# A change to a kernel

A Trainium2 kernel in Tile. Each change is traced through the code before it is run; then its result is given, and at the end why.

## The kernel

This version passes the check below. Lines that stand in the diff are not repeated here, as marked.

~~~python
from contextlib import ExitStack
import concourse.bass as bass
import concourse.tile as tile
from concourse import mybir
from concourse.bass import ts
# ... lines 6 to 11 stand in the diff
PSUM = bass.MemoryType.PSUM
P = 128
# ... lines 14 to 20 stand in the diff
    tc: tile.TileContext,
    x: bass.AP,
    gru_wT: bass.AP,
    gru_b: bass.AP,
    fus_wT: bass.AP,
    fus_b: bass.AP,
    gamma: bass.AP,
    beta: bass.AP,
    fc_wT: bass.AP,
    ffn_ln_w: bass.AP,
    ffn_ln_b: bass.AP,
    proj_wT: bass.AP,
    out: bass.AP,
):
    nc = tc.nc
    B, S, H = x.shape
    L = gru_wT.shape[0]
    F = fc_wT.shape[1]
# ... lines 39 to 371 stand in the diff
    import concourse.tile as _tile
    from concourse.bass_utils import run_bass_kernel_spmd as _run
    L = 4
    def cols(v):
        return v.reshape(-1, P).T
    x = _np.asarray(inputs["x"])
    cond = _np.asarray(inputs["cond_1024"])[:L]
    laid = {
        "x": x,
        "gru_wT": _np.asarray(inputs["ctx_1024"])[:L].transpose(0, 2, 1),
        "gru_b": cond.reshape(L, -1, P).transpose(2, 0, 1),
        "fus_wT": _np.asarray(inputs["L0_xcond_fusion_W"]).T,
        "fus_b": _np.asarray(inputs["L0_xcond_fusion_b"]).reshape(1, -1),
        "gamma": cols(_np.asarray(inputs["L0_xcond_ln_gamma"])),
        "beta": cols(_np.asarray(inputs["L0_xcond_ln_beta"])),
        "fc_wT": _np.asarray(inputs["L0_ffn_W_fc"]).T,
        "ffn_ln_w": cols(_np.asarray(inputs["L0_ffn_ln_w"])),
        "ffn_ln_b": cols(_np.asarray(inputs["L0_ffn_ln_b"])),
        "proj_wT": _np.asarray(inputs["L0_ffn_W_proj"]).T,
    }
    nc = _bacc.Bacc("TRN2", target_bir_lowering=False, num_devices=1)
    arrays, args = {}, []
    for name, a in laid.items():
        a = _np.ascontiguousarray(a)
        arrays[f"in_{name}_dram"] = a
        args.append(
            nc.dram_tensor(f"in_{name}_dram", a.shape, mybir.dt.from_np(a.dtype), kind="ExternalInput").ap()
        )
    args.append(nc.dram_tensor("out_0_dram", x.shape, F32, kind="ExternalOutput").ap())
    with _tile.TileContext(nc) as tc:
        kernel_body(tc, *args)
    r = _run(nc, [arrays], core_ids=[0])
    return r.results[0]["out_0_dram"]
~~~

## The check

Each version is built for the chip and then run in the instruction-level simulator with its race detector on. The run must end, and the outputs must be finite and agree with the reference within bounds. A version can fail by a data race, a semaphore race, a deadlock, NaN or inf, wrong values, a read of memory that it has not written, or a refusal by the build. The simulator fills memory that was never written with NaN and refuses most reads of bytes that still belong to an earlier tile. Tile gives a tile its slot at its first write; tiles of one tag take their slots in the order in which the code first writes them, while other ready work may be reordered; a deadlock over slots is found when the kernel is built.

## Change 1, to the kernel above

~~~diff
--- before.py
+++ after.py
@@ -6,6 +6,7 @@
 from concourse.masks import make_identity
 from concourse._compat import with_exitstack
 F32 = mybir.dt.float32
+F32R = mybir.dt.float32r
 AF = mybir.ActivationFunctionType
 ALU = mybir.AluOpType
 AX = mybir.AxisListType
@@ -14,7 +15,6 @@
 LN_EPS = 1e-5
 Q_EPS = 1e-6
 CLAMP_LO = 1e-8
-CLAMP_HI = 1.0 - 1e-8
 @with_exitstack
 def kernel_body(
     ctx: ExitStack,
@@ -39,333 +39,449 @@
     NC_ = H // P
     NT = S // P
     NF = F // P
-    NQ = F // 512
+    HF = F // 2
     const = ctx.enter_context(tc.tile_pool(name="const", bufs=1))
-    xpool = ctx.enter_context(tc.tile_pool(name="xres", bufs=1))
-    wpool = ctx.enter_context(tc.tile_pool(name="wts", bufs=1))
-    tokp = ctx.enter_context(tc.tile_pool(name="tok", bufs=8))
-    small = ctx.enter_context(tc.tile_pool(name="small", bufs=8))
-    xres = [xpool.tile([P, NT, H], F32, tag=f"x{b}", name=f"x{b}") for b in range(B)]
-    gw = [wpool.tile([P, NC_, H], F32, tag=f"w{l}", name=f"gw{l}") for l in range(L)]
-    def load_x(b):
-        nc.sync.dma_start(out=xres[b], in_=x[b].rearrange("(t p) d -> p t d", p=P))
-    def load_gw(l):
-        nc.scalar.dma_start(out=gw[l], in_=gru_wT[l].rearrange("(c p) h -> p c h", p=P))
+    wp = ctx.enter_context(tc.tile_pool(name="w", bufs=3))
+    rawp = ctx.enter_context(tc.tile_pool(name="raw", bufs=2))
+    hlp = ctx.enter_context(tc.tile_pool(name="hl", bufs=25))
+    hp = ctx.enter_context(tc.tile_pool(name="h", bufs=9))
+    zp = ctx.enter_context(tc.tile_pool(name="z", bufs=11))
+    tokp = ctx.enter_context(tc.tile_pool(name="tok", bufs=10))
+    gp = ctx.enter_context(tc.tile_pool(name="gate", bufs=6))
+    xp = ctx.enter_context(tc.tile_pool(name="x", bufs=5))
+    small = ctx.enter_context(tc.tile_pool(name="small", bufs=6))
+    dram = ctx.enter_context(tc.tile_pool(name="dram", bufs=1, space=bass.MemoryType.DRAM))
+    ps_u = ctx.enter_context(tc.tile_pool(name="ps_u", bufs=2, space=PSUM))
+    ps_t = ctx.enter_context(tc.tile_pool(name="ps_t", bufs=4, space=PSUM))
+    ps_f = ctx.enter_context(tc.tile_pool(name="ps_f", bufs=2, space=PSUM))
+    def wtile(name, shape=(P, 2, NC_, H)):
+        return wp.tile(list(shape), F32R, tag="w", name=name)
+    def raw_tile(name, dt=F32):
+        return rawp.tile([P, NC_, H], dt, tag="raw", name=name)
+    def hl_tile(name):
+        return hlp.tile([P, 512], F32R, tag="hl", name=name)
+    def h_tile(name):
+        return hp.tile([P, 512], F32, tag="h", name=name)
+    def z_tile(name):
+        return zp.tile([P, 512], F32, tag="z", name=name)
+    def tok_tile(name):
+        return tokp.tile([P, 512], F32, tag="tok", name=name)
+    def gate_tile(name):
+        return gp.tile([P, 512], F32, tag="gate", name=name)
+    def x_tile(name):
+        return xp.tile([P, 512], F32, tag="x", name=name)
+    def ps(pool, tag, name):
+        return pool.tile([P, 512], F32, tag=tag, name=name)
     gb = const.tile([P, L, NC_], F32, name="gb")
     gam = const.tile([P, NC_], F32, name="gam")
     bet = const.tile([P, NC_], F32, name="bet")
     fb = const.tile([P, H], F32, name="fb")
     lnw = const.tile([P, NF], F32, name="lnw")
     lnb = const.tile([P, NF], F32, name="lnb")
-    load_x(0)
-    load_gw(0)
-    nc.scalar.dma_start(out=gb, in_=gru_b)
-    nc.scalar.dma_start(out=gam, in_=gamma)
-    nc.scalar.dma_start(out=bet, in_=beta)
-    load_x(1)
-    for l in range(1, L):
-        load_gw(l)
-    nc.scalar.dma_start(out=fb, in_=fus_b.broadcast_to([P, H]))
-    nc.scalar.dma_start(out=lnw, in_=ffn_ln_w)
-    nc.scalar.dma_start(out=lnb, in_=ffn_ln_b)
+    cst = const.tile([P, H], F32, name="cst")
     ident = const.tile([P, P], F32, name="ident")
+    ones = const.tile([P, P], F32, name="ones")
+    meanf = const.tile([P, P], F32, name="meanf")
+    mhalf = const.tile([P, NT], F32, name="mhalf")
+    x1 = dram.tile([B, NT, P, H], F32, name="x1")
+    gws = dram.tile([L + 2, P, 2 * NC_ * H], F32, name="gws")
+    fcs = dram.tile([NC_, P, F], F32, name="fcs")
+    pws = dram.tile([NF // 4, P, 4 * H], F32, name="pws")
+    def w_src(i):
+        src = gru_wT[i] if i < L else fus_wT[(i - L) * H : (i - L + 1) * H, :]
+        return src.rearrange("(c p) h -> p c h", p=P)
+    def first_weights(i):
+        raw = raw_tile(f"raw{i}")
+        nc.sync.dma_start(out=raw, in_=w_src(i))
+        acc = None
+        if i > 0:
+            acc = gate_tile(f"wb{i}")
+            nc.vector.tensor_scalar(acc, raw[:, 0, :], bet[:, 0:1], None, ALU.mult)
+            for c in range(1, NC_):
+                nc.vector.scalar_tensor_tensor(
+                    acc, raw[:, c, :], bet[:, c : c + 1], acc, ALU.mult, ALU.add
+                )
+            for c in range(NC_):
+                nc.vector.tensor_scalar(raw[:, c, :], raw[:, c, :], gam[:, c : c + 1], None, ALU.mult)
+        w = wtile(f"w0_{i}")
+        for c in range(NC_):
+            nc.scalar.copy(w[:, 0, c, :], raw[:, c, :])
+            nc.vector.tensor_tensor(
+                w[:, 1, c, :], raw[:, c, :], w[:, 0, c, :].bitcast(F32), ALU.subtract
+            )
+        nc.sync.dma_start(out=gws[i], in_=w.bitcast(F32).rearrange("p a c h -> p (a c h)"))
+        if 0 < i < L:
+            pb = ps(ps_f, "pf", f"pb{i}")
+            for o in range(NC_):
+                nc.tensor.matmul(
+                    pb[:, o : o + 1], lhsT=acc[:, ts(o, P)], rhs=ones[:, 0:1], start=True, stop=True
+                )
+            nc.vector.tensor_tensor(gb[:, i, :], gb[:, i, :], pb[:, 0:NC_], ALU.add)
+        elif i >= L:
+            pb = ps(ps_f, "pf", f"pb{i}")
+            nc.tensor.matmul(pb, lhsT=ones, rhs=acc, start=True, stop=True)
+            nc.vector.tensor_tensor(fb, fb, pb, ALU.add)
+        return w
+    seen = set()
+    def weights(i, g):
+        if i not in seen:
+            seen.add(i)
+            return first_weights(i)
+        w = wtile(f"w{g}_{i}")
+        nc.sync.dma_start(out=w.bitcast(F32).rearrange("p a c h -> p (a c h)"), in_=gws[i])
+        return w
+    def finish_stats(mv, name):
+        ve = small.tile([P, NT], F32, tag="ve", name=f"ve_{name}")
+        nc.vector.tensor_scalar(ve, mv[:, :, 1], LN_EPS, None, ALU.add)
+        rs = small.tile([P, NT], F32, tag="rs", name=f"rs_{name}")
+        nc.gpsimd.tensor_tensor(rs, ve, mhalf, ALU.pow)
+        nm = small.tile([P, NT], F32, tag="nm", name=f"nm_{name}")
+        nc.vector.scalar_tensor_tensor(nm, mv[:, :, 0], -1.0, rs, ALU.mult, ALU.mult)
+        return nm, rs
+    def norm_tiles(srcs, name):
+        mv = small.tile([P, NT, 2], F32, tag="mv", name=f"mv_{name}")
+        held = []
+        for t in range(NT):
+            src = srcs(t)
+            st = small.tile([P, 6], F32, tag="st", name=f"st_{name}_{t}")
+            nc.vector.bn_stats(st, src)
+            nc.vector.bn_aggr(mv[:, t, :], st)
+            held.append(src)
+        nm, rs = finish_stats(mv, name)
+        toks = []
+        for t in range(NT):
+            tok = tok_tile(f"tok_{name}_{t}")
+            nc.scalar.activation(
+                tok, held[t], AF.Identity, bias=nm[:, t : t + 1], scale=rs[:, t : t + 1]
+            )
+            toks.append(tok)
+        return toks
+    def norm_features(zs, name):
+        def source(t):
+            pt = ps(ps_t, "pt", f"pt_{name}_{t}")
+            for c in range(NC_):
+                nc.tensor.transpose(pt[:, ts(c, P)], zs[c][:, ts(t, P)], ident)
+            return pt
+        return norm_tiles(source, name)
+    def load_x(b, t, src, name):
+        xt = x_tile(name)
+        nc.sync.dma_start(out=xt, in_=src)
+        return xt
+    def norm_x(b, name):
+        return norm_tiles(lambda t: load_x(b, t, x[b, ts(t, P), :], f"x_{name}_{t}"), name)
+    def to_features(toks, name, keep):
+        hi, lo, hs = [], [], []
+        for c in range(NC_):
+            pf = ps(ps_f, "pf", f"pf_{name}_{c}")
+            for t in range(NT):
+                nc.tensor.transpose(pf[:, ts(t, P)], toks[t][:, ts(c, P)], ident)
+            a, b = hl_tile(f"hi_{name}_{c}"), hl_tile(f"lo_{name}_{c}")
+            nc.scalar.copy(a, pf)
+            nc.vector.tensor_tensor(b, pf, a.bitcast(F32), ALU.subtract)
+            hi.append(a)
+            lo.append(b)
+            if keep:
+                h = h_tile(f"h_{name}_{c}")
+                nc.scalar.activation(
+                    h, pf, AF.Identity, bias=bet[:, c : c + 1], scale=gam[:, c : c + 1]
+                )
+                hs.append(h)
+        return hi, lo, hs
+    def gates(w, nhl, l, o, name):
+        hi, lo, _ = nhl
+        u = ps(ps_u, "u", f"u_{name}")
+        ops = [(k, v[c], c) for c in range(NC_) for k, v in ((0, hi), (0, lo), (1, hi))]
+        for i, (k, v, c) in enumerate(ops):
+            nc.tensor.matmul(
+                u, lhsT=w[:, k, c, ts(o, P)], rhs=v, start=(i == 0), stop=(i == len(ops) - 1)
+            )
+        z = z_tile(f"z_{name}")
+        t = gate_tile(f"t_{name}")
+        a = gate_tile(f"a_{name}")
+        nc.scalar.activation(z, u, AF.Sigmoid, bias=gb[:, l, o : o + 1])
+        nc.scalar.activation(t, u, AF.Tanh, bias=gb[:, l, o : o + 1])
+        nc.vector.tensor_scalar(a, z, 1.0, CLAMP_LO, ALU.subtract, ALU.abs_max)
+        nc.vector.tensor_tensor(z, z, t, ALU.mult)
+        return a, z
+    def scan(dst, a, z, backward):
+        d = slice(None, None, -1) if backward else slice(None)
+        nc.vector.tensor_tensor_scan(dst[:, d], a[:, d], z[:, d], 0.0, ALU.mult, ALU.add)
+    state = {}
+    def first_layer(b, w):
+        zf, zb = [], []
+        nhl = state.pop((b, None))
+        for o in range(NC_):
+            a, z = gates(w, nhl, 0, o, f"{b}_0_{o}")
+            f = z_tile(f"zf_{b}_{o}")
+            scan(f, a, z, False)
+            scan(z, a, z, True)
+            zf.append(f)
+            zb.append(z)
+        return [((b, 0), zf, True), ((b, 1), zb, True)]
+    def layer(s, l, w):
+        zs = []
+        nhl = state.pop(s)
+        for o in range(NC_):
+            a, z = gates(w, nhl, l, o, f"{s[0]}{s[1]}_{l}_{o}")
+            scan(z, a, z, s[1] == 1)
+            nc.gpsimd.tensor_tensor(z, z, nhl[2][o], ALU.add)
+            zs.append(z)
+        return [(s, zs, l < L - 1)]
+    def fusion(b, wf):
+        both = [state.pop((b, 0)), state.pop((b, 1))]
+        for t in range(NT):
+            xt = load_x(b, t, x[b, ts(t, P), :], f"xf_{b}_{t}")
+            nc.gpsimd.tensor_tensor(xt, xt, fb, ALU.add)
+            pu = ps(ps_u, "u", f"pu_{b}_{t}")
+            ops = [
+                (v[c], wf[d][:, k, c, :])
+                for d in range(2)
+                for c in range(NC_)
+                for v, k in ((both[d][0], 0), (both[d][0], 1), (both[d][1], 0))
+            ]
+            for i, (v, w) in enumerate(ops):
+                nc.tensor.matmul(
+                    pu, lhsT=v[:, ts(t, P)], rhs=w, start=(i == 0), stop=(i == len(ops) - 1)
+                )
+            nc.vector.tensor_tensor(xt, pu, xt, ALU.add)
+            nc.sync.dma_start(out=x1[b, t], in_=xt)
+        return []
+    def ternary_parts(which):
+        if which == "fc":
+            return [(fc_wT[ts(i, P), :], fcs[i]) for i in range(NC_)]
+        return [
+            (proj_wT[i * 4 * P : (i + 1) * 4 * P, :].rearrange("(k p) h -> p k h", p=P), pws[i])
+            for i in range(NF // 4)
+        ]
+    def flat(ap):
+        return ap.rearrange("p c h -> p (c h)")
+    def as_raw(raw, which):
+        return flat(raw) if which == "fc" else raw
+    sums = {k: const.tile([P, NC_, NC_], F32, name=f"sums_{k}") for k in ("fc", "proj")}
+    halves = {}
+    def absmean(which, i):
+        src, _ = ternary_parts(which)[i]
+        raw = raw_tile(f"am_{which}{i}")
+        nc.sync.dma_start(out=as_raw(raw, which), in_=src)
+        nc.vector.tensor_reduce(sums[which][:, i, :], raw, AX.X, ALU.add, apply_absolute_value=True)
+    def threshold(which):
+        tot = const.tile([P, 1], F32, name=f"tot_{which}")
+        nc.vector.tensor_reduce(tot, sums[which], AX.XY, ALU.add)
+        pth = ps(ps_f, "pf", f"pth_{which}")
+        nc.tensor.matmul(pth[:, 0:1], lhsT=ones, rhs=tot, start=True, stop=True)
+        am = const.tile([P, 1], F32, name=f"absmean_{which}")
+        nc.vector.tensor_scalar(am, pth[:, 0:1], 1.0 / (H * F), Q_EPS, ALU.mult, ALU.add)
+        hi = const.tile([P, 1], F32, name=f"hi_{which}")
+        nc.vector.tensor_scalar(hi, am, 0.5, None, ALU.mult)
+        lo = const.tile([P, 1], F32, name=f"lo_{which}")
+        nc.vector.tensor_scalar(lo, am, -0.5, None, ALU.mult)
+        halves[which] = (hi, lo)
+    def ternary(which, i):
+        src, dst = ternary_parts(which)[i]
+        hi, lo = halves[which]
+        raw = raw_tile(f"tw_{which}{i}")
+        nc.sync.dma_start(out=as_raw(raw, which), in_=src)
+        for c in range(NC_):
+            below = gate_tile(f"below_{which}{i}_{c}")
+            nc.vector.tensor_scalar(below, raw[:, c, :], lo, None, ALU.is_lt)
+            nc.vector.scalar_tensor_tensor(
+                raw[:, c, :], raw[:, c, :], hi, below, ALU.is_gt, ALU.subtract
+            )
+        nc.sync.dma_start(out=dst, in_=flat(raw))
+    side_work = []
+    for which in ("fc", "proj"):
+        side_work += [lambda k=which, i=i: absmean(k, i) for i in range(4)]
+        side_work.append(lambda k=which: threshold(k))
+        side_work += [lambda k=which, i=i: ternary(k, i) for i in range(4)]
+    def block_in(n):
+        toks = norm_tiles(lambda t: load_x(n, t, x1[n, t], f"x1_{n}_{t}"), f"y{n}")
+        return to_features(toks, f"y{n}", False)[:2]
+    class Block:
+        def __init__(self, n):
+            self.n, self.g, self.sum, self.sq, self.po, self.pm = n, {}, None, None, None, None
+        def fc(self, q, y):
+            n = self.n
+            ph = ps(ps_u, "u", f"ph_{n}_{q}")
+            for i, (v, c) in enumerate((v, c) for c in range(NC_) for v in y):
+                nc.tensor.matmul(
+                    ph, lhsT=fcw(c, q), rhs=v[c], start=(i == 0), stop=(i == 2 * NC_ - 1)
+                )
+            g = (z_tile if q % 2 else tok_tile)(f"g_{n}_{q}")
+            nc.scalar.activation(g, ph, AF.Gelu)
+            self.g[q] = g
+            if q == 1:
+                self.sum = h_tile(f"sum_{n}")
+                nc.gpsimd.tensor_tensor(self.sum, self.g[0], g, ALU.add)
+            elif q > 1:
+                nc.gpsimd.tensor_tensor(self.sum, self.sum, g, ALU.add)
+        def mean(self):
+            self.pm = ps(ps_f, "pf", f"pm_{self.n}")
+            nc.tensor.matmul(self.pm, lhsT=meanf, rhs=self.sum, start=True, stop=True)
+        def proj(self, q):
+            n = self.n
+            if q == 0:
+                self.po = [ps(ps_t, "pt", f"po_{n}_{j}") for j in range(NT)]
+            g = self.g.pop(q)
+            nc.vector.tensor_tensor(g, g, self.pm, ALU.subtract)
+            hi, lo = hl_tile(f"gh_{n}_{q}"), hl_tile(f"gl_{n}_{q}")
+            nc.scalar.activation(hi, g, AF.Copy, scale=lnw[:, q : q + 1])
+            nc.vector.scalar_tensor_tensor(
+                lo, g, lnw[:, q : q + 1], hi.bitcast(F32), ALU.mult, ALU.subtract
+            )
+            if q == 0:
+                self.sq = h_tile(f"sq_{n}")
+                nc.scalar.activation(self.sq, g, AF.Square)
+            else:
+                nc.scalar.activation(g, g, AF.Square)
+                nc.vector.tensor_tensor(self.sq, self.sq, g, ALU.add)
+            for i, v in enumerate((hi, lo)):
+                for j in range(NT):
+                    nc.tensor.matmul(
+                        self.po[j], lhsT=v[:, ts(j, P)], rhs=pwt(q),
+                        start=(q == 0 and i == 0), stop=(q == NF - 1 and i == 1),
+                    )
+        def finish(self):
+            n = self.n
+            pq = ps(ps_f, "pf", f"pq_{n}")
+            for j in range(NT):
+                nc.tensor.transpose(pq[:, ts(j, P)], self.sq[:, ts(j, P)], ident)
+            ve = small.tile([P, NT], F32, tag="ve", name=f"vq_{n}")
+            nc.vector.tensor_reduce(ve, pq.rearrange("p (j k) -> p j k", j=NT), AX.X, ALU.add)
+            nc.vector.tensor_scalar(ve, ve, 1.0 / F, LN_EPS, ALU.mult, ALU.add)
+            rs = small.tile([P, NT], F32, tag="rs", name=f"rq_{n}")
+            nc.gpsimd.tensor_tensor(rs, ve, mhalf, ALU.pow)
+            for j in range(NT):
+                xt = gate_tile(f"xo_{n}_{j}")
+                nc.sync.dma_start(out=xt, in_=x1[n, j])
+                nc.gpsimd.tensor_tensor(xt, xt, cst, ALU.add)
+                nc.vector.scalar_tensor_tensor(
+                    xt, self.po[j], rs[:, j : j + 1], xt, ALU.mult, ALU.add
+                )
+                nc.sync.dma_start(out=out[n, ts(j, P), :], in_=xt)
+    fc_half, pw_part = [], []
+    def fcw(c, q):
+        half = NF // 2
+        return fc_half[q // half][:, c, ts(q % half, P)]
+    def pwt(q):
+        for first, t in pw_part:
+            if first <= q < first + t.shape[1]:
+                return t[:, q - first, :]
+    def load_fc(i):
+        w = wtile(f"fc{i}", (P, NC_, HF))
+        for c in range(NC_):
+            nc.sync.dma_start(out=w[:, c, :].bitcast(F32), in_=fcs[c][:, i * HF : (i + 1) * HF])
+        fc_half.append(w)
+    def load_pw():
+        w = wtile("pw0", (P, NF // 2, H))
+        parts = [(0, w, 0), (4, w, 4)]
+        pw_part.append((0, w))
+        for i in range(2):
+            r = raw_tile(f"pw{i + 1}", F32R)
+            pw_part.append((8 + 4 * i, r))
+            parts.append((8 + 4 * i, r, 0))
+        for first, t, at in parts:
+            nc.sync.dma_start(
+                out=t[:, at : at + 4, :].bitcast(F32).rearrange("p k h -> p (k h)"),
+                in_=pws[first // 4],
+            )
+    def proj_bias():
+        acc = h_tile("lnb_acc")
+        nc.vector.tensor_scalar(acc, pwt(0).bitcast(F32), lnb[:, 0:1], None, ALU.mult)
+        for q in range(1, NF):
+            nc.vector.scalar_tensor_tensor(
+                acc, pwt(q).bitcast(F32), lnb[:, q : q + 1], acc, ALU.mult, ALU.add
+            )
+        pc = ps(ps_f, "pf", "pc")
+        nc.tensor.matmul(pc, lhsT=ones, rhs=acc, start=True, stop=True)
+        nc.vector.tensor_copy(cst, pc)
     make_identity(nc, ident)
-    ones = const.tile([P, P], F32, name="ones")
     nc.vector.memset(ones, 1.0)
-    mhalf = const.tile([P, 1], F32, name="mhalf")
+    nc.vector.memset(meanf, 1.0 / F)
     nc.vector.memset(mhalf, -0.5)
-    ngb = const.tile([P, L, NC_], F32, name="ngb")
-    nc.vector.tensor_scalar(ngb, gb, -1.0, None, ALU.mult)
-    def stats(parts, name):
-        st = small.tile([P, NQ, 6], F32, tag="st", name=f"st_{name}")
-        for i, p in enumerate(parts):
-            nc.vector.bn_stats(st[:, i, :], p)
-        mv = small.tile([P, 2], F32, tag="mv", name=f"mv_{name}")
-        nc.vector.bn_aggr(mv, st[:, : len(parts), :].rearrange("p n s -> p (n s)"))
-        ve = small.tile([P, 1], F32, tag="ve", name=f"ve_{name}")
-        nc.vector.tensor_scalar(ve, mv[:, 1:2], LN_EPS, None, ALU.add)
-        rs = small.tile([P, 1], F32, tag="rs", name=f"rs_{name}")
-        nc.gpsimd.tensor_tensor(rs, ve, mhalf, ALU.pow)
-        return mv[:, 0:1], rs
-    def normalise(dst, src, mu_rs):
-        nc.vector.tensor_scalar(dst, src, mu_rs[0], mu_rs[1], ALU.subtract, ALU.mult)
-    def threshold(parts, psum, name):
-        sums = const.tile([P, NC_, NC_], F32, name=f"sums_{name}")
-        for i, p in enumerate(parts):
-            nc.vector.tensor_reduce(
-                sums[:, i, :], p, AX.X, ALU.add, apply_absolute_value=True
-            )
-        tot = const.tile([P, 1], F32, name=f"tot_{name}")
-        nc.vector.tensor_reduce(tot, sums, AX.XY, ALU.add)
-        nc.tensor.matmul(psum, lhsT=ones, rhs=tot, start=True, stop=True)
-        absmean = const.tile([P, 1], F32, name=f"absmean_{name}")
-        nc.vector.tensor_scalar(absmean, psum, 1.0 / (H * F), Q_EPS, ALU.mult, ALU.add)
-        hi = const.tile([P, 1], F32, name=f"hi_{name}")
-        nc.vector.tensor_scalar(hi, absmean, 0.5, None, ALU.mult)
-        lo = const.tile([P, 1], F32, name=f"lo_{name}")
-        nc.vector.tensor_scalar(lo, absmean, -0.5, None, ALU.mult)
-        return hi, lo
-    def ternary(w, below, hi_lo):
-        nc.vector.tensor_scalar(below, w, hi_lo[1], None, ALU.is_lt)
-        nc.vector.scalar_tensor_tensor(w, w, hi_lo[0], below, ALU.is_gt, ALU.subtract)
-    fcw = []
-    with ExitStack() as rec:
-        hp = rec.enter_context(tc.tile_pool(name="h", bufs=6))
-        fusp = rec.enter_context(tc.tile_pool(name="fus", bufs=1))
-        zp = rec.enter_context(tc.tile_pool(name="z", bufs=8))
-        gp = rec.enter_context(tc.tile_pool(name="gate", bufs=2))
-        ps_u = rec.enter_context(tc.tile_pool(name="ps_u", bufs=3, space=PSUM))
-        ps_t = rec.enter_context(tc.tile_pool(name="ps_t", bufs=3, space=PSUM))
-        ps_f = rec.enter_context(tc.tile_pool(name="ps_f", bufs=2, space=PSUM))
-        fw = fusp.tile([P, 2 * NC_, H], F32, name="fw")
-        nc.scalar.dma_start(out=fw, in_=fus_wT.rearrange("(c p) h -> p c h", p=P))
-        for b in range(2, B):
-            load_x(b)
-        def to_features(toks, dst, name, affine):
-            for c in range(NC_):
-                pf = ps_f.tile([P, S], F32, tag="pf", name=f"pf_{name}_{c}")
-                for t in range(NT):
-                    nc.tensor.transpose(pf[:, ts(t, P)], toks[t][:, ts(c, P)], ident)
-                if affine:
-                    nc.scalar.activation(
-                        dst[:, c, :], pf, AF.Identity,
-                        bias=bet[:, c : c + 1], scale=gam[:, c : c + 1],
-                    )
-                else:
-                    nc.scalar.copy(dst[:, c, :], pf)
-        def norm_tiles(source, name):
-            toks, held = [], None
-            for t in range(NT + 1):
-                nxt = None
-                if t < NT:
-                    src = source(t)
-                    nxt = (src, stats([src], f"{name}_{t}"))
-                if held is not None:
-                    tok = tokp.tile([P, H], F32, tag="tok", name=f"tok_{name}_{t}")
-                    normalise(tok, *held)
-                    toks.append(tok)
-                held = nxt
-            return toks
-        def norm_features(zs, name):
-            def source(t):
-                pt = ps_t.tile([P, H], F32, tag="pt", name=f"pt_{name}_{t}")
-                for c in range(NC_):
-                    nc.tensor.transpose(pt[:, ts(c, P)], zs[c][:, ts(t, P)], ident)
-                return pt
-            return norm_tiles(source, name)
-        def gates(h, l, o, name):
-            u = ps_u.tile([P, S], F32, tag="u", name=f"u_{name}")
-            for c in range(NC_):
-                nc.tensor.matmul(
-                    u, lhsT=gw[l][:, c, ts(o, P)], rhs=h[:, c, :],
-                    start=(c == 0), stop=(c == NC_ - 1),
-                )
-            z = zp.tile([P, S], F32, tag="z", name=f"z_{name}")
-            t = gp.tile([P, S], F32, tag="t", name=f"t_{name}")
-            a = gp.tile([P, S], F32, tag="a", name=f"a_{name}")
-            nc.scalar.activation(a, u, AF.Sigmoid, bias=ngb[:, l, o : o + 1], scale=-1.0)
-            nc.scalar.activation(z, u, AF.Sigmoid, bias=gb[:, l, o : o + 1])
-            nc.scalar.activation(t, u, AF.Tanh, bias=gb[:, l, o : o + 1])
-            nc.gpsimd.tensor_scalar(a, a, CLAMP_HI, CLAMP_LO, ALU.min, ALU.max)
-            nc.vector.tensor_tensor(z, z, t, ALU.mult)
-            return a, z
-        def scan(dst, a, z, backward):
-            d = slice(None, None, -1) if backward else slice(None)
-            nc.vector.tensor_tensor_scan(dst[:, d], a[:, d], z[:, d], 0.0, ALU.mult, ALU.add)
-        state = {}
-        xT = {}
-        def first_layer(b):
-            zf, zb = [], []
-            for o in range(NC_):
-                a, z = gates(xT[b], 0, o, f"{b}_0_{o}")
-                f = zp.tile([P, S], F32, tag="z", name=f"zf_{b}_{o}")
-                scan(f, a, z, False)
-                scan(z, a, z, True)
-                zf.append(f)
-                zb.append(z)
-            state[b, 0] = xT.pop(b)
-            return [((b, 0), zf), ((b, 1), zb)]
-        def layer(s, l):
-            zs = []
-            for o in range(NC_):
-                a, z = gates(state[s], l, o, f"{s[0]}{s[1]}_{l}_{o}")
-                scan(z, a, z, s[1] == 1)
-                nc.gpsimd.tensor_tensor(z, z, state[s][:, o, :], ALU.add)
-                zs.append(z)
-            return [(s, zs)]
-        def fusion(b):
-            hs = [state.pop((b, 0)), state.pop((b, 1))]
-            for t in range(NT):
-                xt = xres[b][:, t, :]
-                nc.gpsimd.tensor_tensor(xt, xt, fb, ALU.add)
-                pu = ps_u.tile([P, H], F32, tag="u", name=f"pu_{b}_{t}")
-                for k in range(2 * NC_):
-                    nc.tensor.matmul(
-                        pu, lhsT=hs[k // NC_][:, k % NC_, ts(t, P)], rhs=fw[:, k, :],
-                        start=(k == 0), stop=(k == 2 * NC_ - 1),
-                    )
-                nc.vector.tensor_tensor(xt, pu, xt, ALU.add)
-            return []
-        to_norm, to_turn, count = [], [], [0]
-        def step(item=None):
-            made = item() if item is not None else []
-            count[0] += 1
-            while to_turn:
-                to_turn.pop(0)()
-            while to_norm:
-                key, zs = to_norm.pop(0)
-                name = f"n{count[0]}_{len(to_norm)}"
-                if zs is None:
-                    toks = norm_tiles(lambda t, b=key: xres[b][:, t, :], name)
-                    def turn(b=key, toks=toks, name=name):
-                        xT[b] = hp.tile([P, NC_, S], F32, tag="h", name=f"xT_{b}")
-                        to_features(toks, xT[b], name, False)
-                else:
-                    toks = norm_features(zs, name)
-                    def turn(s=key, toks=toks, name=name):
-                        if s not in state:
-                            state[s] = hp.tile([P, NC_, S], F32, tag="h", name=f"h_{s[0]}{s[1]}")
-                        to_features(toks, state[s], name, True)
-                to_turn.append(turn)
-            to_norm.extend(made)
-        to_norm.append((0, None))
-        step()
-        to_norm.append((1, None))
-        step()
-        for b in range(0, B, 2):
-            if b:
-                to_norm.append((b + 1, None))
-            step(lambda: first_layer(b))
-            if b:
-                step(lambda: fusion(b - 2))
-            step(lambda: first_layer(b + 1))
-            if b:
-                step(lambda: fusion(b - 1))
-            else:
-                step()
-            for l in range(1, L):
-                for s in ((b, 0), (b, 1), (b + 1, 0), (b + 1, 1)):
-                    if l == L - 1 and s == (b + 1, 0) and b + 2 < B:
-                        to_norm.append((b + 2, None))
-                    step(lambda: layer(s, l))
-                if b + 2 >= B:
-                    if l == 1:
-                        load_fc = [0, 1]
-                    else:
-                        load_fc = [l]
-                    for c in load_fc:
-                        w = wpool.tile([P, NQ, 512], F32, tag=f"w{c}", name=f"fcw{c}")
-                        nc.sync.dma_start(
-                            out=w, in_=fc_wT[ts(c, P), :].rearrange("p (q f) -> p q f", q=NQ)
-                        )
-                        fcw.append(w)
-        step()
-        step(lambda: fusion(B - 2))
-        pth = ps_u.tile([P, 512], F32, tag="u", name="pth_fc")
-        hl = threshold(fcw, pth[:, 0:1], "fc")
-        for c in range(NC_):
-            below = hp.tile([P, NQ, 512], F32, tag="h", name=f"below_fc{c}")
-            ternary(fcw[c], below, hl)
-        fusion(B - 1)
-    TB = 2
-    NB = B * S // (TB * P)
-    pwp = ctx.enter_context(tc.tile_pool(name="pw", bufs=1))
-    gpool = ctx.enter_context(tc.tile_pool(name="g", bufs=2 * TB))
-    ypool = ctx.enter_context(tc.tile_pool(name="y", bufs=2))
-    htp = ctx.enter_context(tc.tile_pool(name="ht", bufs=4))
-    ps_h = ctx.enter_context(tc.tile_pool(name="ps_h", bufs=3, space=PSUM))
-    ps_x = ctx.enter_context(tc.tile_pool(name="ps_x", bufs=2, space=PSUM))
-    ps_o = ctx.enter_context(tc.tile_pool(name="ps_o", bufs=3, space=PSUM))
-    NP_ = NF // NC_
-    pw = []
-    for i in range(NC_):
-        w = pwp.tile([P, NP_, H], F32, tag=f"pw{i}", name=f"pw{i}")
-        nc.sync.dma_start(
-            out=w, in_=proj_wT[i * NP_ * P : (i + 1) * NP_ * P, :].rearrange("(k p) h -> p k h", p=P)
-        )
-        pw.append(w)
-    def x_tile(n, j):
-        t = n * TB + j
-        return xres[t // NT][:, t % NT, :]
-    def block_in(n):
-        yT = ypool.tile([P, NC_, TB * P], F32, tag="yT", name=f"yT_{n}")
-        srcs = [x_tile(n, j) for j in range(TB)]
-        found = [stats([s], f"y{n}_{j}") for j, s in enumerate(srcs)]
-        toks = []
-        for j in range(TB):
-            tok = tokp.tile([P, H], F32, tag="tok", name=f"ytok_{n}_{j}")
-            normalise(tok, srcs[j], found[j])
-            toks.append(tok)
-        for c2 in range(NC_ // 2):
-            px = ps_x.tile([P, 2, TB * P], F32, tag="px", name=f"py_{n}_{c2}")
-            for i in range(2):
-                for j in range(TB):
-                    nc.tensor.transpose(
-                        px[:, i, ts(j, P)], toks[j][:, ts(2 * c2 + i, P)], ident
-                    )
-            nc.scalar.copy(yT[:, 2 * c2 : 2 * c2 + 2, :], px)
-        return yT
-    def block_fc(n, yT):
-        gs = []
-        for j in range(TB):
-            g = gpool.tile([P, NQ, 512], F32, tag="g", name=f"g_{n}_{j}")
-            for q in range(NQ):
-                ph = ps_h.tile([P, 512], F32, tag="ph", name=f"ph_{n}_{j}_{q}")
-                for c in range(NC_):
-                    nc.tensor.matmul(
-                        ph, lhsT=yT[:, c, ts(j, P)], rhs=fcw[c][:, q, :],
-                        start=(c == 0), stop=(c == NC_ - 1),
-                    )
-                nc.scalar.activation(g[:, q, :], ph, AF.Gelu)
-            normalise(g, g, stats([g[:, q, :] for q in range(NQ)], f"g{n}_{j}"))
-            gs.append(g)
-        return gs
-    def block_proj(n, gs):
-        po = [ps_o.tile([P, H], F32, tag="po", name=f"po_{n}_{j}") for j in range(TB)]
-        def turned(k):
-            px = ps_x.tile([P, 2, TB * P], F32, tag="px", name=f"px_{n}_{k}")
-            for j in range(TB):
-                nc.tensor.transpose(px[:, 0, ts(j, P)], gs[j][:, k // 4, ts(k % 4, P)], ident)
-            ht = htp.tile([P, TB * P], F32, tag="ht", name=f"ht_{n}_{k}")
-            if k % 2:
-                nc.scalar.activation(
-                    ht, px[:, 0, :], AF.Identity, bias=lnb[:, k : k + 1], scale=lnw[:, k : k + 1]
-                )
-            else:
-                nc.vector.tensor_scalar(
-                    ht, px[:, 0, :], lnw[:, k : k + 1], lnb[:, k : k + 1], ALU.mult, ALU.add
-                )
-            return ht
-        ht = turned(0)
-        for k in range(NF):
-            nxt = turned(k + 1) if k + 1 < NF else None
-            for j in range(TB):
-                nc.tensor.matmul(
-                    po[j], lhsT=ht[:, ts(j, P)], rhs=pw[k // NP_][:, k % NP_, :],
-                    start=(k == 0), stop=(k == NF - 1),
-                )
-            ht = nxt
-        for j in range(TB):
-            t = n * TB + j
-            xt = x_tile(n, j)
-            nc.vector.tensor_tensor(xt, po[j], xt, ALU.add)
-            nc.sync.dma_start(out=out[t // NT, ts(t % NT, P), :], in_=xt)
-    yT = block_in(0)
-    gs = block_fc(0, yT)
-    yT = block_in(1)
-    pth = ps_h.tile([P, 512], F32, tag="ph", name="pth_proj")
-    hl = threshold(pw, pth[:, 0:1], "proj")
-    for w in pw:
-        below = gpool.tile([P, NP_, H], F32, tag="g", name="below_proj")
-        ternary(w, below, hl)
-    for n in range(NB):
-        nxt = None
-        if n + 1 < NB:
-            nxt = block_fc(n + 1, yT)
-        if n + 2 < NB:
-            yT = block_in(n + 2)
-        block_proj(n, gs)
-        gs = nxt
+    to_norm, to_turn, count = [], [], [0]
+    def step(item=None):
+        count[0] += 1
+        turning, to_turn[:] = list(to_turn), []
+        norming, to_norm[:] = list(to_norm), []
+        made = item() if item is not None else []
+        for key, toks, keep, name in turning:
+            state[key] = to_features(toks, name, keep)
+        for i, (key, zs, keep) in enumerate(norming):
+            name = f"n{count[0]}_{i}"
+            toks = norm_x(key[0], name) if zs is None else norm_features(zs, name)
+            to_turn.append((key, toks, keep, name))
+        to_norm.extend(made)
+    to_norm.append(((0, None), None, False))
+    step()
+    nc.sync.dma_start(out=gb, in_=gru_b)
+    w_next = weights(0, 0)
+    nc.sync.dma_start(out=gam, in_=gamma)
+    nc.sync.dma_start(out=bet, in_=beta)
+    nc.sync.dma_start(out=fb, in_=fus_b.broadcast_to([P, H]))
+    nc.sync.dma_start(out=lnw, in_=ffn_ln_w)
+    nc.sync.dma_start(out=lnb, in_=ffn_ln_b)
+    to_norm.append(((1, None), None, False))
+    step()
+    wf = None
+    NG = B // 2
+    for g in range(NG):
+        b = 2 * g
+        w = w_next
+        if g:
+            wf = [weights(L, g), weights(L + 1, g)]
+            to_norm.append(((b + 1, None), None, False))
+        step(lambda: first_layer(b, w))
+        if g:
+            step(lambda: fusion(b - 2, wf))
+        step(lambda: first_layer(b + 1, w))
+        if g:
+            step(lambda: fusion(b - 1, wf))
+        else:
+            step()
+        for l in range(1, L):
+            w = weights(l, g)
+            for s in ((b, 0), (b, 1), (b + 1, 0), (b + 1, 1)):
+                if l == L - 1 and s == (b + 1, 0) and g + 1 < NG:
+                    to_norm.append(((b + 2, None), None, False))
+                step(lambda: layer(s, l, w))
+            if g and side_work:
+                for _ in range(3):
+                    if side_work:
+                        side_work.pop(0)()
+        if g + 1 < NG:
+            w_next = weights(0, g + 1)
+    while side_work:
+        side_work.pop(0)()
+    wf = [weights(L, NG), weights(L + 1, NG)]
+    load_fc(0)
+    step()
+    step(lambda: fusion(B - 2, wf))
+    step(lambda: fusion(B - 1, wf))
+    load_fc(1)
+    load_pw()
+    LAG = 3
+    y = block_in(0)
+    cur = Block(0)
+    for q in range(NF):
+        cur.fc(q, y)
+        if q == 4:
+            proj_bias()
+        if q == 8:
+            y_next = block_in(1)
+    for n in range(B):
+        nxt = Block(n + 1) if n + 1 < B else None
+        y = y_next
+        for q in range(NF + LAG):
+            if q < NF and nxt is not None:
+                nxt.fc(q, y)
+            if q == LAG - 1:
+                cur.mean()
+            if q >= LAG:
+                cur.proj(q - LAG)
+            if q == 6 and n + 2 < B:
+                y_next = block_in(n + 2)
+        cur.finish()
+        cur = nxt
 def kernel(**inputs):
     import numpy as _np
     import concourse.bacc as _bacc
~~~

### Trace

1. The hunks.
- Header: adds `F32R` and drops `CLAMP_HI`.
- Pools: tags `w` 3, `raw` 2, `hl` 25, `h` 9, `z` 11, `tok` 10, `gate` 6, `x` 5. PSUM has `u` 2, `pt` 4, `pf` 2. DRAM tiles `x1`, `gws`, `fcs`, `pws` are new.
- Weights: a hi/lo split with gamma and beta folded in, then bounced through `gws`.
- Norm: a batched `norm_tiles`, with the affine applied on ScalarE.
- Gates: three matmuls per chunk, and `a` from `abs_max`.
- `step`: turning and norming lists are taken before the item.
- FFN: `Block` with `fc`, `mean`, `proj`, `finish`, and a main loop with `LAG = 3`.

2. Shapes: the tiles `[P, 512]` and the scans imply S = H = 512, and four parts of each ternary matrix match F = 2048. So NC_ = 4, NT = 4, NF = 16. B comes from inputs not printed; the passing code's `range(2, B)` and pairing suggest at least 4.

3. Space in bytes per partition. `w` 3×16384 = 49152, `raw` 2×8192 = 16384, `hl` 25×2048 = 51200, `h` 18432, `z` 22528, `tok` 20480, `gate` 12288, `x` 10240. That is 200704. Constants: `fb` and `cst` 4096, `ident`, `ones`, `meanf` 1536, the rest about 600. `small` is 5 tags × 6 × 32 = 960. The total is near 207900, against about 208 KiB = 212992. PSUM is 2+4+2 = 8 banks. Both fit.

4. Are operands legal? `nc.sync.dma_start(out=w.bitcast(F32)...` avoids a casting DMA on a hardware queue; the Trainium skill's DMA page says a float32r destination always casts, and casts belong to GpSimd. GpSimd touches only SBUF, such as `rs, ve, mhalf`, `z, z, nhl[2][o]`, `xt, xt, fb`. VectorE ops have at most one PSUM input each, such as `b, pf, a.bitcast(F32)`. Matmuls pair F32R with F32R, or F32 with F32. Nothing printed refuses these.

5. Are states ready? An item made at step k is normed at k+1 and turned at k+2. For g = 0, `first_layer(0)` at step 3 yields states at step 5, the empty `step()`; `layer((0,0))` runs at step 6. For g = 1, fusion of `b-2` comes five steps after stream 0's last layer. At the end, `step()` turns (B-1,0) and the fusion(B-2) step turns (B-1,1), before fusion(B-1). Each `state.pop` finds its key.

6. Does the algebra hold? `acc` sums raw·beta before raw is scaled by gamma; it goes into `gb` through `acc[:, ts(o, P)]` with a column of ones, and into `fb` through `ones`. The last layer has `keep` false, and fusion weights carry gamma. In the FFN, `g - pm` centres, `lnw` scales, `rs` multiplies after projection, and `cst` adds the beta term. These agree with the old form.

7. Slots in the recurrence. At the first `layer((b,0))`, turning adds eight `h` tiles while four of (b,1) live: 12 against 9. The sixth new one waits for `layer((b,1))`, which comes later but needs only its existing `hl`, `z`, `gate` and `u`. Those are free and of other tags, so this work proceeds. In group 1, `hl` reaches 16 + 16 against 25; the wait ends with `fusion(b - 1, wf)`, which writes no `hl` tile. `z` at `first_layer(1)` needs 16 against 11; the norm of the first layer's tiles, writing `pt` and `tok`, frees them. These waits resolve.

8. `w`: `w_next` and two `wf` fill three slots in group 1, and earlier layers' readers precede them. At the end `wf`, `wf`, `fc0`, then `fc1` and `pw0` follow both fusions. This closes.

9. The FFN loop and tag `tok`. `g = (z_tile if q % 2 else tok_tile)` puts even q on `tok`. Block 0's fill: at q = 8, five `tok` tiles live (0, 2, 4, 6, 8), and `block_in(1)` takes four more: 9 of 10. Its transposes free four; after q = 15 eight are live.

10. Main loop, n = 0, by hand.
- q = 0: `nxt.fc(0)` makes 9.
- q = 2: `nxt.fc(2)` makes 10.
- q = 3: `cur.proj(0)` frees tile 0, leaving 9.
- q = 4: `nxt.fc(4)` makes 10; `proj(1)` frees a `z`.
- q = 5: `proj(2)` leaves 9.
- q = 6: `nxt.fc(6)` makes 10; `proj(3)` frees a `z`.

So at `if q == 6 and n + 2 < B:` the current block holds q = 4, 6, 8, 10, 12, 14, and the next holds 0, 2, 4, 6. All ten slots are live, and `block_in(2)` asks for four.

11. Can a slot free later by reordering, as in step 7? The only readers that release a `tok` slot here are `cur.proj(4)` and its even successors; the next block's are released by its own projections, later still. `proj(4)` writes `hi, lo = hl_tile(...)`: tag `hl`. Its first write comes after, in code order, the eight `hl` tiles that `to_features` writes inside `block_in(2)`.

12. What do those eight need? `nc.tensor.transpose(pf[:, ts(t, P)], toks[t][:, ts(c, P)], ident)` for all four t, then `nc.scalar.copy(a, pf)`. All four `tok` tiles of `block_in(2)` must exist before even the first `hl` tile is written. Free `hl` space (25 less y's eight and few others) does not help, as tiles of one tag are first written in code order.

13. The cycle: `block_in(2)`'s `tok` waits for g[4] to be released; g[4] is last read in `proj(4)` by `nc.scalar.activation(hi, g, ...)`, the `lo` write and the square; `hi` waits its turn behind `block_in(2)`'s `hl`; those wait for its `tok`. Unlike step 7, the releasing work writes a tile of a tag queued behind the blocked work. The subtraction `g, g, self.pm` can run, but does not end g's life.

14. Remaining places. `po` fills `pt` until `finish`, and `block_in` does not use `pt`. `pm` holds one `pf`; the other serves `block_in`. `sum` and `sq` sit on `h`, with few live. DRAM bounce tiles are written and read under one tile name with tracked accesses. No race or bad value arises in these.

15. Weighing: the slot cycle in step 13 needs only B ≥ 3 and exists on any schedule that keeps tag order, and the build meets it before any run. The forecast is a deadlock over `tok` and `hl` at the first `block_in(n + 2)`.

Verdict before the run: it deadlocks (chance of passing: 14 in 100).

### Result

The version deadlocked.

~~~text
DeadlockException: Deadlock detected!
Tile xo_1_2_14090 (needed by I-14091, InstDMACopy from kernel.py::355) is waiting for a slot of tag 'gate' of pool 'gate' (bufs=6); all of that tag's slots are held by xo_0_0_13541, xo_0_1_13546, xo_0_2_13551, xo_0_3_13556, xo_1_0_14080, xo_1_1_14085.
Tile x1_3_1_13717 (needed by I-13718, InstDMACopy from kernel.py::168) is waiting for a slot of tag 'x' of pool 'x' (bufs=5); all of that tag's slots are held by x1_2_0_13173, x1_2_1_13178, x1_2_2_13183, x1_2_3_13188, x1_3_0_13712.
Tile tok_y2_0_13199 (needed by I-13200, InstActivation from kernel.py::154) is waiting for a slot of tag 'tok' of pool 'tok' (bufs=10); all of that tag's slots are held by g_0_10_12959, g_0_12_12983, g_0_14_13007, g_0_4_12796, g_0_6_12840, g_0_8_12864, g_1_0_13031, g_1_2_13055, g_1_4_13100, g_1_6_13154.
Tile ph_1_11_13351 (needed by I-13352, InstMatmult from kernel.py::306) is waiting for a slot of tag 'u' of pool 'ps_u' (bufs=2); all of that tag's slots are held by ph_1_10_13324, ph_1_8_13270.
If the tiles on a line above must be live at the same time, raise bufs= for their tag or give some of them another tag.
  line 517, in kernel: with _tile.TileContext(nc) as tc:
~~~

## Trying a fix

Step 13 found this cycle. In the message `tok_y2_0` waits on tag `tok` (bufs=10), held by `g_0_4` to `g_0_14` and `g_1_0` to `g_1_6`. A repair must take the normalised tiles off `tok`; tag `h` has 9 slots and few live there.

~~~diff
--- before.py
+++ after.py
@@ -139,5 +139,5 @@
         nc.vector.scalar_tensor_tensor(nm, mv[:, :, 0], -1.0, rs, ALU.mult, ALU.mult)
         return nm, rs
-    def norm_tiles(srcs, name):
+    def norm_tiles(srcs, name, make=tok_tile):
         mv = small.tile([P, NT, 2], F32, tag="mv", name=f"mv_{name}")
         held = []
@@ -151,5 +151,5 @@
         toks = []
         for t in range(NT):
-            tok = tok_tile(f"tok_{name}_{t}")
+            tok = make(f"tok_{name}_{t}")
             nc.scalar.activation(
                 tok, held[t], AF.Identity, bias=nm[:, t : t + 1], scale=rs[:, t : t + 1]
@@ -295,5 +295,5 @@
         side_work += [lambda k=which, i=i: ternary(k, i) for i in range(4)]
     def block_in(n):
-        toks = norm_tiles(lambda t: load_x(n, t, x1[n, t], f"x1_{n}_{t}"), f"y{n}")
+        toks = norm_tiles(lambda t: load_x(n, t, x1[n, t], f"x1_{n}_{t}"), f"y{n}", h_tile)
         return to_features(toks, f"y{n}", False)[:2]
     class Block:
~~~

At `q == 6` tag `h` holds the next block's sum, the current `sq` and four normalised tiles: 6 of 9. Tag `tok` then carries only even `g` tiles and peaks at exactly 10. Tag `hl` has 16 tiles of two inputs plus the projection pairs, within 25. No space is added. The main risk is a later numeric or build fault that the deadlock hid. Chance of passing: 84 in 100.

The patched version was refused by the build.

~~~text
DOES NOT COMPILE: (TensorScalarPtr: I-262)Source Kernel "kernel:"File "kernel.py",line 203 [INTERNAL_ERROR] [NCC_IXCG864] ISA check failed
 6# 0x0000555FEFB8D59B in bin/walrus_driver
[cut]
~~~

### A second try, on top of the first

The deadlock is gone, and the build now reaches code generation, so a second fault shows that the first hid. The message names a `TensorScalarPtr`, I-262, at line 203, with `ISA check failed`; its tail is cut. Counting on from line 168, the DMA in `load_x`, line 203 is `nc.vector.tensor_scalar(a, z, 1.0, CLAMP_LO, ALU.subtract, ALU.abs_max)` in `gates`. The change brought that line in. Its operands are ordinary F32 SBUF tiles and immediates, so the operation pair is the likely cause: `ALU.abs_max` occurs nowhere else, while `subtract` with a scalar served the passing kernel. A repair must give the same value, the larger of 1 - z and `CLAMP_LO`, without `abs_max`. Since a sigmoid lies between 0 and 1, a multiply by -1 with an add of 1, then a plain `max`, supplies it.

~~~diff
--- before.py
+++ after.py
@@ -201,5 +201,6 @@
         nc.scalar.activation(z, u, AF.Sigmoid, bias=gb[:, l, o : o + 1])
         nc.scalar.activation(t, u, AF.Tanh, bias=gb[:, l, o : o + 1])
-        nc.vector.tensor_scalar(a, z, 1.0, CLAMP_LO, ALU.subtract, ALU.abs_max)
+        nc.vector.tensor_scalar(a, z, -1.0, 1.0, ALU.mult, ALU.add)
+        nc.vector.tensor_scalar(a, a, CLAMP_LO, None, ALU.max)
         nc.vector.tensor_tensor(z, z, t, ALU.mult)
         return a, z
~~~

The pair `ALU.mult, ALU.add` already appears with immediates in the passing kernel, and `ALU.max` served its clamp on GpSimd. The product with -1 is exact, so 1 - z rounds as before. Both instructions read `z` before the line that overwrites it or touch only `a`, and Tile orders them. No tile is added, so the slot counts stand. What remains is a further refused instruction behind this one, or a value error not yet run. Chance of passing: 80 in 100.

The patched version passed the check.

The run confirms that both patches together pass the check; the patched version was not run on a chip. It does not tell whether `ALU.abs_max` alone or its pairing was refused. The patch cures both faults and gives up the clamp in one instruction. "must take the normalised tiles off `tok`" is too strong: the `g_{n}_{q}` line could be mended instead. "only even `g` tiles" holds for the FFN; `norm_x` and `norm_features` keep `tok`.

## Why change 1 failed

Slots: tiles of one tag are first written in code order, so a release cannot come early if the work that leads to it writes a tag queued behind the blocked tile. The message does not name `hl`, so that link rests on the code and this rule; the `u`, `x` and `gate` lines look like consequences. Before the change, results had pool `g` and rows had `tok`.

Operations: the slot check says nothing of what an instruction may encode. Code generation makes its own ISA check afterwards, and it refused the `subtract` and `abs_max` form of `tensor_scalar` in `gates`. Before the change, `a` came from its own sigmoid with `scale=-1.0`, clamped on GpSimd by `ALU.min, ALU.max`. The patched version keeps `a` derived from `z`, as the change intended, with `mult`, `add` and `max`.

On a chip. The build stops while the instructions are being ordered, so no program exists and nothing reaches a chip.

The trace in hindsight. Steps 10 to 13 decided the deadlock. Step 13 is false in one detail: "last read in `proj(4)` by `nc.scalar.activation(hi, g, ...)`, the `lo` write and the square" omits the true last read, `nc.vector.tensor_tensor(self.sq, self.sq, g, ALU.add)`; the cycle is unaffected. Step 4 is false in "Nothing printed refuses these", if it is read to cover the `tensor_scalar` in `gates`: it weighed dtypes and memories, not the operations. Step 2 inferred B from unprinted inputs; `x1_3_1` shows at least 4, enough for step 15. The waits of steps 7 and 8 do not appear in the message.

To carry over. When long-lived results are put on a tag that a prefetch also uses, count the live tiles at the prefetch, then check whether the work up to and including the last use that frees one first writes a tile of a tag queued behind that prefetch. Check each newly used ALU operation, and each new pair of them in one instruction, apart from that, since a deadlock hides a refusal that comes later in the build.
